# A change to a kernel

A Trainium2 kernel in raw Bass. Each change is traced through the code before it is run; then its result is given, and at the end why.

## The inputs

From the reference program:

~~~python
kernel_name = 'mk_conv_preact_d2_conv_nchw256_r2_e0f8a0'
~~~

The reference program's inputs, by name, type and shape:

~~~text
x: float32 [4, 128, 32, 32]
L0_conv_w_off: float32 [27, 128, 3, 3]
L0_conv_b_off: float32 [27]
L0_conv_weight: float32 [128, 128, 3, 3]
L0_conv_bias: float32 [128]
L0_conv_gamma: float32 [128]
L0_conv_beta: float32 [128]
L1_conv_w1: float32 [128, 128, 3, 3]
L1_conv_gamma1: float32 [128]
L1_conv_beta1: float32 [128]
L1_conv_w2: float32 [128, 128, 3, 3]
L1_conv_gamma2: float32 [128]
L1_conv_beta2: float32 [128]
~~~

## The kernel

This version passes the check below. Parts that the changes do not touch are left out, as marked.

~~~python
from contextlib import ExitStack
import concourse.bass as bass
from concourse import mybir
F32 = mybir.dt.float32
F32R = mybir.dt.float32r
I32 = mybir.dt.int32
ALU = mybir.AluOpType
ACT = mybir.ActivationFunctionType
AX = mybir.AxisListType
B, C, H, W = 4, 128, 32, 32
P = 128
K = 3
# ... lines 13 to 17 left out
BIG = 512
FOLDS = 4
REACH = 2
WR, WC = 6, 19
KW = WR * WC
# ... lines 23 to 25 left out
CH = (PAIRS + 1) // 2
CHUNKS = B * CH
# ... lines 28 to 32 left out
WROWS = 8
WGRPS = H // WROWS
SPECULATED = 3
RING = 2
ROWS = H + 2
PW = W + 2
# ... lines 39 to 41 left out
def build(nc, x, w_off, b_off, wd, bias, gamma, beta, w1, g1, be1, w2, g2, be2, out):
# ... lines 43 to 47 left out
    with ExitStack() as ctx:
        def sb(name, shape, dt=F32, of=None):
            return (of or ctx).enter_context(nc.sbuf_tensor(name, shape, dt))
        def sem(name):
            return ctx.enter_context(nc.semaphore(name))
        GN0, GN8, GN1, BN1, BN2 = range(5)
        xs = sb("xs", [P, B, HW])
        xb = sb("xb", [P, B, HW])
        xhi = sb("xhi", [P, RING * ROWS, PW], F32R)
# ... lines 57 to 67 left out
        vt = sb("vt", [P, 2, TAPS, KW])
# ... lines 69 to 90 left out
        st = sb("st", [P, 5, 2 * B, 6])
# ... lines 92 to 106 left out
        with ExitStack() as own:
# ... lines 108 to 114 left out
            vany = sb("vany", [P, 2, 4, P], F32, own)
            sany = sb("sany", [P, 2, 4, P], F32, own)
            bxf = sb("bxf", [P, TAPS], F32, own)
            byf = sb("byf", [P, NT, TAPS * TR], F32, own)
            colf = sb("colf", [P, W], F32, own)
            rowj = sb("rowj", [P, NT], F32, own)
        r1 = sb("r1", [P, B, HW])
        PS = ctx.enter_context(nc.psum_tensor("PS", [P, 2 * B, BIG], F32))
        OFF_PS = [PS[0:STACK, 4 + m, :] for m in range(4)]
        OM_PS = [PS[:, 4 + m, 0:4 * STACK].rearrange("p (j y c) -> p j y c", j=4, y=K) for m in range(4)]
        T_PS = [PS[:, 2 * m:2 * m + 2, :].rearrange("p a (k c) -> p (a k) c", c=P) for m in range(2)]
        S_PAIR = [PS[0:KW, u, :].rearrange("p (t n) -> p t n", n=P // 2) for u in range(2)]
        S_LAST = PS[0:KW, 2, 0:P]
        WD_PS = [PS[:, m, 0:K * P] for m in (6, 2, 3)]
        V_PS = [PS[:, 3 + 2 * u:5 + 2 * u, 0:2 * TAPS * HALF] for u in range(2)]
        O_PS = PS[:, 7, 0:WROWS * W]
        Q_PS = PS[:, 2, P:P + K * P]
        FZ_PS = [PS[:, m, 0:P] for m in range(2)]
        FO_PS = [PS[:, 2 + m, 0:P] for m in range(2)]
        x_half = [sem(f"x_half{h}") for h in range(2)]
        x_in = [sem(f"x_in{b}") for b in range(B)]
        woff_in, wd_in, w1_in, w2_in, vec_in, boff_in = (
            sem(n) for n in ("woff_in", "wd_in", "w1_in", "w2_in", "vec_in", "boff_in"))
        gps, consts, dch, pads, zeroed, tabs, tab_ok = (
            sem(n) for n in ("gps", "consts", "dch", "pads", "zeroed", "tabs", "tab_ok"))
        gn_in, gn_mean, gn_dev, gn_msq, gn_var, gn_std, gn_ok = (
            sem(n) for n in ("gn_in", "gn_mean", "gn_dev", "gn_msq", "gn_var", "gn_std", "gn_ok"))
        xhi_top, xhi_ok, xlo_ok, xlo_pool, xn_ok, xn_late = (
            sem(n) for n in ("xhi_top", "xhi_ok", "xlo_ok", "xlo_pool", "xn_ok", "xn_late"))
        xt_mm, xthi_ok, xtlo_ok, zpad_out = sem("xt_mm"), sem("xthi_ok"), sem("xtlo_ok"), sem("zpad_out")
        xt_out = [sem(f"xt_out{b}") for b in range(B)]
        patch_in = [sem(f"patch_in{i}") for i in range(PATCHES)]
        woff_t, woff_hi, woff_ok = sem("woff_t"), sem("woff_hi"), sem("woff_ok")
        wd_t, wd_hi, wd_ok = sem("wd_t"), sem("wd_hi"), sem("wd_ok")
        off_mm, off_tail, off_sum, off_t = (sem(n) for n in ("off_mm", "off_tail", "off_sum", "off_t"))
        rep_in = [sem(f"rep_in{b}") for b in range(B)]
        mask_ok, far_in, far_t, far_ok = (sem(n) for n in ("mask_ok", "far_in", "far_t", "far_ok"))
        hat_d, hat_a, hat_ok, rowm_ok, vt_ok = (sem(n) for n in ("hat_d", "hat_a", "hat_ok", "rowm_ok", "vt_ok"))
        s_mm, shi_ok, slo_ok = sem("s_mm"), sem("shi_ok"), sem("slo_ok")
        v_mm, vhi_ok, vlo_ok = sem("v_mm"), sem("vhi_ok"), sem("vlo_ok")
        o_mm, y_ok, y_done = sem("o_mm"), sem("y_ok"), sem("y_done")
        tern_fold, tern_ex, tern_in, tern_tr, tern_rd, tern_bc, tern_th, tern_c, tern_b, tern_ok = (
            sem(n) for n in ("tern_fold", "tern_ex", "tern_in", "tern_tr", "tern_rd", "tern_bc", "tern_th",
                             "tern_c", "tern_b", "tern_ok"))
        q_t, q_ok = sem("q_t"), sem("q_ok")
        f_om, f_pos, f_xn, f_xl, f_xw, f_zmm, f_z, f_v, f_s, f_mm, f_y, f_any = (
            sem(n) for n in ("f_om", "f_pos", "f_xn", "f_xl", "f_xw", "f_zmm", "f_z", "f_v", "f_s", "f_mm", "f_y", "f_any"))
        y_norm, x1_ok = sem("y_norm"), sem("x1_ok")
        c1_mm, c2_mm = sem("c1_mm"), sem("c2_mm")
        r1_first, r1_ok, r1hi_ok, r1lo_ok = (sem(n) for n in ("r1_first", "r1_ok", "r1hi_ok", "r1lo_ok"))
        f_scaled, f_relu, out_done = (sem(n) for n in ("f_scaled", "f_relu", "out_done"))
        out_ok = [sem(f"out_ok{n}") for n in range(2 * B)]
        POOL_CHUNKS = 3
        ACT_STORES = (4, 6)
        v_bias, v_gamma, v_beta, v_g1, v_be1, v_g2, v_be2 = (vec[:, i:i + 1] for i in range(7))
        def order(n, b):
            return {GN0: min(b, 2), GN8: 3 + 2 * b, GN1: 4 + 2 * b, BN1: 3 + 2 * B, BN2: 4 + 2 * B}[n]
        IN_LOOP = [(n, b) for b in range(B - 1) for n in (GN8, GN1) if (n, b) != (GN1, B - 2)]
        def images(n, b):
            return slice(b, B if n == GN0 and b == 2 else b + 1)
        def group_sums(n, b):
            at = images(n, b)
            if n == GN0:
                return PS[:, 7, at], PS[:, 7, B + at.start:B + at.stop]
            bank, col = (2, P) if (n, b) in IN_LOOP else (7, 0)
            col += 4 * (2 * b + (n == GN1))
            return PS[:, bank, col:col + 1], PS[:, bank, col + 2:col + 3]
        def scale_of(n, b):
            return nsm[:, n, 8, b:b + 1]
        def shift_of(n, b):
            return nsm[:, n, 9, b:b + 1]
# ... lines 186 to 190 left out
        def chunk(m, n):
            return m[:, n // 2, (n % 2) * BIG:(n % 2 + 1) * BIG]
        def ychunk(n):
            return plain(n // 2)[:, (n % 2) * BIG:(n % 2 + 1) * BIG]
        def chunk_rows(img, n):
            r = n // 2 % RING * ROWS + 1 + (n % 2) * (H // 2)
            return img[:, r:r + H // 2, 1:1 + W]
        def square(a):
            return a.rearrange("p (h w) -> p h w", w=W)
# ... lines 200 to 225 left out
        def v_parts(n, u):
# ... lines 227 to 233 left out
            else:
                slot = s % 16
# ... lines 236 to 243 left out
        def tap_out(m, h, k):
            r0, r1 = tap_rows(h, k)
            return square(m)[:, r0:r1, :]
        def tap_in(img, b, h, k):
            r0, r1 = tap_rows(h, k)
# ... lines 249 to 267 left out
        def _(sp):
            for h in range(2):
                sp.dma_start(chunk(xs, h), chunk(x_v, h)).then_inc(x_half[h], 16)
# ... lines 271 to 283 left out
            def replicate(b):
                sp.wait_ge(mask_ok, b + 1)
                for ky in range(1, K):
                    for src, dst, j in ((0, ky * GRP, 0), (P - ky * GRP, 0, 1)):
                        n = P - ky * GRP if j == 0 else ky * GRP
                        sp.dma_start(omr[dst:dst + n, b, K - 1 - ky, j:j + H // 4, :],
                                     omr[src:src + n, b, K - 1, 0:H // 4, :]).then_inc(rep_in[b], 16)
# ... lines 291 to 318 left out
            for n in range(2 * B):
                if n not in ACT_STORES:
                    sp.wait_ge(out_ok[n], 1)
                    sp.dma_start(chunk(out_v, n), ychunk(n)).then_inc(out_done, 16)
            sp.wait_ge(out_done, 16 * 2 * B)
        @block.gpsimd
        def _(pool):
# ... lines 326 to 344 left out
            for img in (xhi, xlo):
# ... lines 346 to 356 left out
            def fold_weights(i, level):
                n = C * TAPS >> level + 1
                if level == 0:
                    pool.wait_ge((w1_in, w2_in)[i], 16)
                else:
                    pool.wait_ge(tern_fold, FOLDS * i + level)
                src = fold[i] if level else wraw[i]
                g.tensor_tensor(fold[i][:, 0:n], src[:, 0:n], src[:, n:2 * n], ALU.add).then_inc(tern_fold, 1)
            def low_parts(b):
                pool.wait_ge(xn_ok, 1) if b == 0 else pool.wait_ge(xn_late, b - 1)
# ... lines 367 to 373 stand in the diff
                if n % CH == 0:
                    pool.wait_ge(rep_in[n // CH], 64)
                if n >= HATS:
                    pool.wait_ge(vt_ok, n - HATS + 1)
# ... lines 378 to 383 left out
            def outer(n):
                pool.wait_ge(hat_d, 2 * n + 2)
                pool.wait_ge(hat_ok, n + 1)
                if n >= 2:
                    pool.wait_ge(vt_ok, n - 1)
                g.tensor_tensor(rowm[:, n % 2, :, :].rearrange("p (y x) r -> p y x r", y=K),
                                hat_rows(n).rearrange("p (y x r) -> p y x r", y=K, x=K),
                                om_at(n, 2 * TAPS).unsqueeze(3).to_broadcast([P, K, K, WR]), ALU.mult).then_inc(rowm_ok, 1)
# ... lines 392 to 394 left out
                g.tensor_tensor(vt[:, n % 2, :, :].rearrange("p t (r j) -> p t r j", r=WR),
                                rowm[:, n % 2, :, :].unsqueeze(3).to_broadcast([P, TAPS, WR, WC]),
                                hat_cols(n).rearrange("p (t j) -> p t j", t=TAPS).unsqueeze(2)
                                .to_broadcast([P, TAPS, WR, WC]), ALU.mult).then_inc(vt_ok, 1)
# ... lines 399 to 414 stand in the diff
                pool.wait_ge(f_relu, n + 1)
                g.tensor_tensor(ychunk(n), ychunk(n), chunk(xs, n), ALU.add).then_inc(out_ok[n], 1)
        @block.tensor
        def _(pe):
# ... lines 419 to 422 left out
            for k in range(TAPS):
                last = t.transpose(PS[:, 0, k * OFFC:(k + 1) * OFFC], v[:, k, :], ident[0:OFFC, 0:OFFC])
            last.then_inc(woff_t, 1)
            def turn_deformable(m):
                if m == 0:
                    pe.wait_ge(wd_in, 16)
                v = wd_raw[:, :].rearrange("o (c k) -> o k c", k=TAPS)
                for k in range(K * m, K * m + K):
                    last = t.transpose(WD_PS[m][:, (k % K) * P:(k % K + 1) * P], v[:, k, :], ident[:, :])
                last.then_inc(wd_t, 1)
            def group_mean(n, b):
                pe.wait_ge(gn_in, order(n, b) + 1)
                t.matmul(group_sums(n, b)[0], (g16 if n == GN8 else g32)[:, :], mv[:, n, images(n, b), 0],
                         start=True, stop=True).then_inc(gn_mean, 1)
            def group_square(n, b):
                pe.wait_ge(gn_dev, order(n, b) + 1)
                t.matmul(group_sums(n, b)[1], (g16 if n == GN8 else g32)[:, :], nsm[:, n, 1, images(n, b)],
# ... lines 440 to 447 stand in the diff
                else:
                    pe.wait_ge(xn_late, b - 1)
                    pe.wait_ge(xtlo_ok, b - 1)
                if b == 1:
# ... lines 452 to 454 left out
                last.then_inc(xt_mm, 1)
            def offset_part(b, h, part):
                if (b, h, part) == (0, 0, 0):
# ... lines 458 to 467 stand in the diff
                    pe.wait_ge(gn_var, order(GN0, 2) + 1)
                if b >= 2:
                    pe.wait_ge(off_sum, 2 * b + h - 3)
                r = b % RING * ROWS + 1 + h * (H // 2)
                for kx, lo in PASSES[part]:
                    last = t.matmul(OFF_PS[(2 * b + h) % 4], woffT[:, lo, kx, :], (xhi, xlo)[part][:, r:r + H // 2, kx:kx + W],
                                    start=(part, lo, kx) == (0, 0, 0), stop=(part, kx) == (1, K - 1))
                    for sums, n, at in SUMS.get((b, h, part), ()):
                        if (kx, lo) == at:
                            sums(GN0, n)
                if part:
                    last.then_inc(off_mm, 1)
            PASSES = [[(kx, lo) for lo in range(2) for kx in range(K)], [(kx, 0) for kx in range(K)]]
            def turn_offsets(b):
# ... lines 482 to 484 left out
                for step in range(K):
                    if step:
                        pe.wait_ge(off_t, 2 * (K * b + step))
                    for j in range(4):
                        for half in range(2):
                            ky = (step + half) % K
                            at = slice(ky * GRP, ky * GRP + GRP)
                            r = 4 * (4 * half + j) + ky
# ... lines 493 to 508 stand in the diff
            offset_part(1, 0, 1)
            turn_image(1)
            offset_conv(1, 1)
            turn_image(2)
            offset_conv(2, 0)
            turn_offsets(1)
            turn_image(3)
            offset_conv(2, 1)
            offset_conv(3, 0)
            def turn_pairs_out(n):
                pe.wait_ge(vt_ok, n + 1)
# ... lines 520 to 523 left out
                for tap in range(first_taps(n)):
                    for u in range(pairs(n)):
                        at = slice(u * P // 2, (u + 1) * P // 2)
                        ins = t.transpose(S_PAIR[u][:, tap, :], vt[at, n % 2, tap, :], ident[at, at])
                        if tap == first_taps(n) - 1:
                            ins.then_inc(s_mm, 1 if pairs(n) == 2 else 3)
            def turn_last_out(n):
                if pairs(n) == 2:
                    if n:
                        pe.wait_ge(slo_ok, 3 * n)
                    t.transpose(S_LAST, vt[:, n % 2, TAPS - 1, :], ident[:, :]).then_inc(s_mm, 1)
            def sample(n, u):
# ... lines 536 to 544 left out
                hi, lo = (by_pair(m, n)[:, u, :, :].rearrange("k t (q w) -> k q t w", q=2) for m in (shi, slo))
# ... lines 546 to 554 left out
            def combine(b, k, piece):
# ... lines 556 to 561 left out
                for tap in PIECES[piece]:
                    ky, kx = K - 1 - tap // K, tap % K
                    s = (WROWS * k + ky) % 16
                    hi, lo = (m[:, s:s + WROWS, tap, :] for m in (vhi, vlo))
# ... lines 566 to 570 left out
            def far_turn():
                pe.wait_ge(far_in, 1)
                t.transpose(PS[0:1, 2, P:2 * P], far[:, B:B + 1], ident[:, :]).then_inc(far_t, 1)
# ... lines 574 to 588 left out
            def beside(n):
# ... lines 590 to 601 left out
                for b in range(B - 1):
                    for m, first in ((GN8, CH * (b + 1) + 3), (GN1, CH * (b + 2) + 1)):
# ... lines 604 to 606 left out
                        if (m, b) in IN_LOOP and n == first + 1:
                            group_square(m, b)
                            return gn_var, order(m, b) + 1
                return None
            def slot(n):
                if n >= 0:
                    sample(n, 0)
                if n == 0:
                    turn_offsets(B - 1)
                    turn_pairs_out(n + 2)
                    turn_last_out(n + 2)
                if piece_at(n, 0):
                    combine(*piece_at(n, 0))
                if n >= 0:
                    sample(n, 1)
                used = None
                if n > 0 and n + 1 < CHUNKS:
                    pe.wait_ge(slo_ok, 3 * n + 6)
                    used = beside(n)
                if n and n + 2 < CHUNKS:
                    turn_pairs_out(n + 2)
                if piece_at(n, 1):
                    combine(*piece_at(n, 1))
                if n and n + 2 < CHUNKS:
                    if used:
                        pe.wait_ge(*used)
# ... lines 633 to 640 stand in the diff
                    last.then_inc(done, 1)
            def convolutions():
                between = {(0, 0): [(group_mean, GN1, B - 2)],
                           (0, 1): [(group_square, GN1, B - 2), (group_mean, GN8, B - 1)],
                           (0, 2): [(group_square, GN8, B - 1)],
                           (1, 2): [(group_mean, GN1, B - 1)], (1, 3): [(group_square, GN1, B - 1)]}
                for b in range(B):
                    for m in range(4):
                        if (b, m) not in ((0, 0), (0, 1)):
                            conv_part(q1, b, m // 2, m % 2, c1_mm)
                        if b == 0 and m == 0:
                            continue
                        for sums, n, i in between.get((b, m - 1 if b == 0 else m), ()):
                            sums(n, i)
                for b in range(B):
                    for m in range(4):
# ... lines 657 to 664 stand in the diff
            near = pe.value_load(fari[0:1, 0:1], min_val=0, max_val=1)
            with pe.If(near == 1):
                for n in range(SPECULATED, CHUNKS):
                    slot(n)
                conv_part(q1, 0, 0, 0, c1_mm)
                for piece in range(1, len(PIECES)):
                    combine(B - 1, WGRPS - 1, piece)
                conv_part(q1, 0, 0, 1, c1_mm)
                pe.wait_ge(y_ok, WGRPS * B)
                convolutions()
            with pe.Else():
                t.matmul(O_PS, wdhi[:, 0, :], vhi[:, 0:WROWS, TAPS - 1, :], start=False, stop=True).then_inc(o_mm, 1)
                pe.wait_ge(shi_ok, 3 * (SPECULATED + 2))
                pe.wait_ge(vt_ok, SPECULATED + 4)
# ... lines 679 to 681 left out
                pe.sem_inc(s_mm, 3 * (CHUNKS - SPECULATED - 2))
                for b in range(B):
                    with pe.Fori(0, TAPS) as k:
                        it = b * TAPS + k
                        for j in range(NT):
# ... lines 687 to 689 left out
                            win = [xwin[:, part, j % 2, :, :].rearrange("p r w -> p (r w)") for part in range(2)]
# ... lines 691 to 705 left out
                pe.wait_ge(gn_var, order(*IN_LOOP[-1]) + 1)
# ... lines 707 to 715 left out
        def _(act):
# ... lines 717 to 724 left out
            a.activation(woff_part(0), woff_sum, ACT.Copy).then_inc(woff_hi, 1)
            def root(n, b):
                if n in (GN8, GN1):
                    act.wait_ge(gn_var, order(n, b) + 1)
                    a.activation(nsm[:, n, 3, images(n, b)], nsm[:, n, 2, images(n, b)], ACT.Sqrt).then_inc(gn_std, 1)
                    return
                if n in (BN1, BN2):
                    act.wait_ge(gn_in, order(n, b) + 1)
                    var = mv[:, n, 0:1, 1]
                else:
                    act.wait_ge(gn_msq, order(n, b) + 1)
                    var = group_sums(n, b)[1]
                a.activation(nsm[:, n, 3, images(n, b)], var, ACT.Sqrt, bias=eps[:, 0:1]).then_inc(gn_std, 1)
            def heads(n, b):
                act.wait_ge(gn_ok, order(n, b) + 1)
                if b >= RING:
                    act.wait_ge(off_mm if n == GN0 else c1_mm, 2 * (b - RING) + 2)
                parts = ((0, H // 2 + 1, xhi_top), (H // 2 + 1, H, xhi_ok)) if (n, b) == (GN0, 0) else ((0, H, xhi_ok),)
                for r0, r1, done in parts:
                    a.activation(inner(xhi, b)[:, r0:r1, :], square(xs[:, b, :])[:, r0:r1, :], ACT.Identity,
                                 bias=shift_of(n, b), scale=scale_of(n, b)).then_inc(done, 1)
            def whole(n, b):
                a.activation(plain(b), xs[:, b, :], ACT.Identity, bias=shift_of(n, b),
                             scale=scale_of(n, b)).then_inc(xn_ok, 1)
            def normalise_y(b):
                act.wait_ge(gn_ok, order(GN8, b) + 1)
                a.activation(plain(b), plain(b), ACT.Identity, bias=shift_of(GN8, b),
                             scale=scale_of(GN8, b)).then_inc(y_norm, 1)
# ... lines 753 to 761 left out
            def pixels_hi(b):
# ... lines 763 to 765 left out
                a.activation(xtt[:, b % 2, :, 0, :], T_PS[b % 2], ACT.Copy).then_inc(xthi_ok, 1)
# ... lines 767 to 776 left out
            def weights_hi(n):
# ... lines 778 to 780 left out
                for u in range(pairs(n)):
                    a.activation(by_pair(shi, n)[:, u, 0:first_taps(n), :], S_PAIR[u][:, 0:first_taps(n), :],
                                 ACT.Copy).then_inc(shi_ok, 1 if pairs(n) == 2 else 3)
                if pairs(n) == 2:
                    act.wait_ge(s_mm, 3 * n + 3)
                    a.activation(by_pair(shi, n)[:, :, TAPS - 1, :], S_LAST.rearrange("k (u p) -> k u p", u=2),
                                 ACT.Copy).then_inc(shi_ok, 1)
# ... lines 788 to 802 left out
            def copy_weights(i):
                act.wait_ge(q_t, i + 1)
                a.activation((q1, q2)[i // K][:, i % K * K:i % K * K + K, :],
                             Q_PS.rearrange("p (k o) -> p k o", k=K), ACT.Copy).then_inc(q_ok, 1)
            def beside(n):
                for b in range(B - 1):
# ... lines 809 to 816 left out
                    if b < B - 2 and n == CH * (b + 2) + 5:
                        whole(GN1, b)
# ... lines 819 to 822 left out
            def slot(n):
                if n >= 0:
                    sampled_hi(n, 0)
                if n + 4 < CHUNKS:
                    hats(n + 4)
                if ends_in(n):
                    output(*ends_in(n))
                if n in TURNS:
                    copy_weights(TURNS.index(n))
                if n >= 0:
                    sampled_hi(n, 1)
                if n + 2 < CHUNKS:
                    weights_hi(n + 2)
                beside(n)
            def finish():
                root(GN1, B - 2)
                root(GN8, B - 1)
                normalise_y(B - 1)
                heads(GN1, B - 2)
                whole(GN1, B - 2)
                root(GN1, B - 1)
                heads(GN1, B - 1)
# ... lines 845 to 852 stand in the diff
                    dst, src, done = ((chunk(r1, n), PS[:, n, :], r1_ok), (chunk_rows(xhi, n), square(PS[:, n, :]), r1hi_ok))[hi]
                    a.activation(dst, src, ACT.Relu, bias=shift_of(BN1, 0), scale=scale_of(BN1, 0)).then_inc(done, 1)
                root(BN2, 0)
                act.wait_ge(gn_ok, order(BN2, 0) + 1)
                for n in range(2 * B):
                    act.wait_ge(f_scaled, n + 1)
                    a.activation(ychunk(n), ychunk(n), ACT.Relu, bias=shift_of(BN2, 0)).then_inc(f_relu, 1)
                for n in ACT_STORES:
                    act.wait_ge(out_ok[n], 1)
                    act.dma_start(chunk(out_v, n), ychunk(n)).then_inc(out_done, 16)
            def deformable_hi(m):
                act.wait_ge(wd_t, m + 1)
                a.activation(wdhi[:, K * m:K * m + K, :], WD_PS[m].rearrange("p (k o) -> p k o", k=K),
# ... lines 866 to 873 stand in the diff
            heads(GN0, 1)
            whole(GN0, 1)
            tail(0)
            tail(1)
# ... lines 878 to 888 left out
            tail(4)
            hats(1)
            masks(1)
            pixels_hi(3)
# ... lines 893 to 900 stand in the diff
                slot(n)
                if n == 0:
                    masks(3)
            act.wait_ge(far_ok, 1)
            near = act.value_load(fari[0:1, 0:1], min_val=0, max_val=1)
            with act.If(near == 1):
                for n in range(SPECULATED, CHUNKS):
                    slot(n)
# ... lines 909 to 912 left out
            with act.Else():
                act.wait_ge(vt_ok, SPECULATED + 4)
                act.wait_ge(hat_d, 2 * SPECULATED + 10)
                act.wait_ge(o_mm, PIECES_SPECULATED + 1)
                act.sem_inc(hat_ok, CHUNKS - SPECULATED - 4)
# ... lines 918 to 920 left out
                for q in range(4):
                    for r in range(4):
                        a.activation(omu[q * GRP:(q + 1) * GRP, :, :].rearrange("p (m r) c -> p m r c", r=4)[:, :, r, :]
                                     .rearrange("p (b j) c -> p b j c", b=B),
                                     omr[r * GRP:(r + 1) * GRP, :, K - 1, 0:H // 4, :], ACT.Copy).then_inc(f_om, 1)
                act.sem_inc(f_z, 2)
                for b in range(B):
                    act.wait_ge(f_xw, b * TAPS * NT * 2) if b else None
                    a.activation(inner(xhi, 0), square(xs[:, b, :]), ACT.Identity, bias=shift_of(GN0, b),
                                 scale=scale_of(GN0, b)).then_inc(f_xn, 1)
                    a.activation(xnt[:, :], xs[:, b, :], ACT.Identity, bias=shift_of(GN0, b),
                                 scale=scale_of(GN0, b)).then_inc(f_xn, 1)
                    with act.Fori(0, TAPS) as k:
                        it = b * TAPS + k
                        for j in range(NT):
                            act.wait_ge(f_zmm, it * NT + j + 1)
                            act.wait_ge(f_mm, it * NT)
                            a.activation(zany[:, j * P:(j + 1) * P], FZ_PS[j % 2], ACT.Copy).then_inc(f_z, 1)
# ... lines 939 to 953 left out
        def _(dve):
            d = nc.vector
            steps = [0]
            def link(ins):
                steps[0] += 1
                ins.then_inc(dch, 1)
# ... lines 960 to 971 left out
            def deviation(n, b):
                s = small(n, b)
                dve.wait_ge(gn_mean, order(n, b) + 1)
# ... lines 975 to 977 left out
            def variance(n, b):
                s = small(n, b)
                if n in (BN1, BN2):
                    dve.wait_ge(gn_in, order(n, b) + 1)
                    d.tensor_scalar(s[4], mv[:, n, 0:1, 0], -1.0, None, ALU.mult)
                    d.tensor_scalar(s[7], mv[:, n, 0:1, 1], EPS, -0.5, ALU.add, ALU.mult).then_inc(gn_var, 1)
                elif n != GN0:
                    dve.wait_ge(gn_msq, order(n, b) + 1)
                    d.tensor_scalar(s[2], group_sums(n, b)[1], EPS, None, ALU.add)
                    d.tensor_scalar(s[7], group_sums(n, b)[1], EPS, -0.5, ALU.add, ALU.mult).then_inc(gn_var, 1)
            def scale_shift(n, b, weight=None, shift=None):
                s = small(n, b)
                dve.wait_ge(gn_std, order(n, b) + 1)
                if n == GN0:
                    d.tensor_scalar(s[7], group_sums(n, b)[1], EPS, -0.5, ALU.add, ALU.mult).then_inc(gn_var, 1)
# ... lines 993 to 997 left out
                elif weight is None:
                    link(d.scalar_tensor_tensor(out=s[1], in0=s[5], scalar=s[5], in1=s[7], op0=ALU.mult, op1=ALU.mult))
                else:
                    inverse = s[6]
                    d.scalar_tensor_tensor(out=s[1], in0=s[5], scalar=s[5], in1=s[7], op0=ALU.mult, op1=ALU.mult)
                    link(d.tensor_scalar(s[6], s[5], weight, None, ALU.mult))
                link(d.scalar_tensor_tensor(out=s[8], in0=s[1], scalar=1.5, in1=inverse, op0=ALU.add, op1=ALU.mult))
                if weight is None:
                    d.tensor_tensor(s[9], s[4], s[8], ALU.mult).then_inc(gn_ok, 1)
                else:
                    d.scalar_tensor_tensor(out=s[9], in0=s[4], scalar=s[8], in1=shift, op0=ALU.mult,
                                           op1=ALU.add).then_inc(gn_ok, 1)
            def half_stats(n, b, h):
                src = xs[:, b, :] if n != GN8 else plain(b)
                return d.bn_stats(st[:, n, 2 * b + h, :], src[:, h * BIG:(h + 1) * BIG])
            def image_stats(n, b, last=True, halves=(0, 1)):
                for h in halves:
                    if (n, b) == (GN0, 0):
                        dve.wait_ge(x_half[h], 16)
                    ins = half_stats(n, b, h)
                link(ins)
                ins = d.bn_aggr(mv[:, n, b, :], st[:, n, 2 * b:2 * b + 2, :])
                if last:
                    ins.then_inc(gn_in, 1)
            def stats_x1(b):
                dve.wait_ge(x1_ok, 2 * b + 2)
# ... lines 1024 to 1030 stand in the diff
                if m % 2 == 0:
                    dve.wait_ge((w1_in, w2_in)[i], 16)
                d.tensor_reduce(tw[:, 3 * i + 1 + m % 2:3 * i + 2 + m % 2], wraw[i][:, :], AX.X,
                                (ALU.max, ALU.min)[m % 2]).then_inc(tern_ex, 1)
            def weights_sums():
                dve.wait_ge(tern_fold, 2 * FOLDS)
                for i in range(2):
                    d.tensor_reduce(tw[:, 3 * i:3 * i + 1], fold[i][:, 0:C * TAPS >> FOLDS], AX.X, ALU.add)
                dve.wait_ge(tern_ex, 4)
                v = tw[:, 0:6].rearrange("p (i c) -> p i c", c=3)[:, :, 2]
                d.tensor_scalar(v, v, -1.0, None, ALU.mult).then_inc(tern_in, 1)
            def weights_reduce():
                dve.wait_ge(tern_tr, 1)
                d.tensor_reduce(tw[0:6, 6:7], Q_PS[0:6, 0:P], AX.X, ALU.add)
                link(d.tensor_reduce(tw[0:6, 7:8], Q_PS[0:6, 0:P], AX.X, ALU.max))
                d.tensor_scalar(tw[0:6, 8:14], ident[0:6, 0:6], tw[0:6, 6:7], None, ALU.mult)
                d.tensor_scalar(tw[0:6, 14:20], ident[0:6, 0:6], tw[0:6, 7:8], None, ALU.mult).then_inc(tern_rd, 1)
            def weights_thresholds():
# ... lines 1049 to 1051 left out
                d.tensor_scalar(mean, every[:, 0, :, 0], 1.0 / (C * C * TAPS), None, ALU.mult)
                link(d.tensor_scalar(low, every[:, 1, :, 2], -1.0, None, ALU.mult))
                d.tensor_tensor(top, every[:, 1, :, 1], mean, ALU.subtract)
                d.tensor_scalar(neg, mean, -1.0, None, ALU.mult)
# ... lines 1056 to 1081 left out
            def largest(b):
                dve.wait_ge(off_sum, 2 * b + 2)
                ins = d.tensor_reduce(far[:, b:b + 1], omr[:, b, K - 1, 0:H // 4, 0:2 * TAPS], AX.XY, ALU.max,
# ... lines 1085 to 1092 left out
            def weights_lo(n):
                for u in range(pairs(n)):
                    dve.wait_ge(shi_ok, 3 * n + (u + 1 if pairs(n) == 2 else 3))
                    src, hi, lo = (m[:, 0:first_taps(n), :] for m in (S_PAIR[u], by_pair(shi, n)[:, u, :, :], by_pair(slo, n)[:, u, :, :]))
                    d.tensor_tensor(lo, src, hi, ALU.subtract).then_inc(slo_ok, 1 if pairs(n) == 2 else 3)
# ... lines 1098 to 1108 left out
            def beside(n):
# ... lines 1110 to 1113 left out
                for b in range(B - 1):
# ... lines 1115 to 1119 left out
                    if b < B - 2:
                        if n == CH * (b + 2):
                            stats_x1(b)
                        if n == CH * (b + 2) + 3:
                            scale_shift(GN1, b)
                        if n == CH * (b + 2) + 6:
                            tails(GN1, b)
                if TERN <= n < TERN + 11 and n not in (TERN + 5, TERN + 6):
                    tern_step(n - TERN)
            def sums_read(n):
# ... lines 1130 to 1133 left out
                for b in range(B - 1):
                    for m, first in ((GN8, CH * (b + 1) + 3), (GN1, CH * (b + 2) + 1)):
                        if (m, b) in IN_LOOP and n == first:
                            deviation(m, b)
                        if (m, b) in IN_LOOP and n == first + 1:
                            variance(m, b)
            def slot(n):
                if n >= 0:
                    sampled_lo(n, 0)
                    sums_read(n)
                    sampled_lo(n, 1)
                if n + 2 < CHUNKS:
                    weights_lo(n + 2)
                beside(n)
# ... lines 1148 to 1156 stand in the diff
                scale_shift(GN8, B - 1, v_gamma, v_beta)
                dve.wait_ge(y_norm, B)
                d.tensor_tensor(xs[:, B - 1, :], xs[:, B - 1, :], plain(B - 1), ALU.add).then_inc(x1_ok, 2)
                stats_x1(B - 1)
                tails(GN1, B - 2)
                deviation(GN1, B - 1)
                variance(GN1, B - 1)
                scale_shift(GN1, B - 1)
                tails(GN1, B - 1)
                def conv_stats(n, done):
                    for m in range(2 * B):
                        dve.wait_ge(done, m + 1)
                        ins = d.bn_stats(st[:, n, m, :], PS[:, m, :])
                    link(ins)
                    d.bn_aggr(mv[:, n, 0, :], st[:, n, :, :]).then_inc(gn_in, 1)
                conv_stats(BN1, c1_mm)
# ... lines 1173 to 1184 stand in the diff
                scale_shift(BN2, 0, v_g2, v_be2)
                dve.wait_ge(gn_ok, order(BN2, 0) + 1)
                for n in range(2 * B):
                    d.scalar_tensor_tensor(out=ychunk(n), in0=PS[:, n, :], scalar=scale_of(BN2, 0), in1=chunk(r1, n),
                                           op0=ALU.mult, op1=ALU.add).then_inc(f_scaled, 1)
                for n in range(POOL_CHUNKS, 2 * B):
                    dve.wait_ge(f_relu, n + 1)
                    d.tensor_tensor(ychunk(n), ychunk(n), chunk(xs, n), ALU.add).then_inc(out_ok[n], 1)
# ... lines 1193 to 1199 left out
            link(d.scalar_tensor_tensor(out=cf[:, 0:1], in0=cf[:, 2:3], scalar=float(COL0[1]), in1=cf[:, 1:2],
                                        op0=ALU.mult, op1=ALU.subtract))
            d.tensor_scalar(ctab[:, :, :], ctab[:, :, :], cf[:, 0:1], None, ALU.add).then_inc(tab_ok, 1)
# ... lines 1203 to 1208 left out
            def deformable_lo(m):
                dve.wait_ge(wd_hi, m + 1)
                d.tensor_tensor(wdlo[:, K * m:K * m + K, :], WD_PS[m].rearrange("p (k o) -> p k o", k=K),
                                wdhi[:, K * m:K * m + K, :], ALU.subtract).then_inc(wd_ok, 1)
            def whole_late(b):
                dve.wait_ge(gn_ok, order(GN0, b) + 1)
# ... lines 1215 to 1224 stand in the diff
            deformable_lo(1)
            deviation(GN0, 2)
            tails(GN0, 1)
            def pixels_lo(b):
                dve.wait_ge(xthi_ok, b + 1)
                d.tensor_tensor(xtt[:, b % 2, :, 1, :], T_PS[b % 2], xtt[:, b % 2, :, 0, :], ALU.subtract).then_inc(xtlo_ok, 1)
            def offsets(n):
                dve.wait_ge(off_t, 2 * K * (n // 2 + 1))
                d.tensor_reduce(omr[:, n // 2, K - 1, 4 * (n % 2):4 * (n % 2) + 4, 0:OFFC],
                                OM_PS[n % 4][:, :, :, 0:OFFC].rearrange("p j y c -> p j c y"), AX.X, ALU.add).then_inc(off_sum, 1)
            dve.wait_ge(pads, 11)
            deformable_lo(2)
            pixels_lo(0)
            offsets(0)
            offsets(1)
# ... lines 1240 to 1248 stand in the diff
            pixels_lo(3)
            largest(1)
            slot(-2)
            offsets(4)
            offsets(5)
            largest(2)
            slot(-1)
# ... lines 1256 to 1258 left out
            for n in range(SPECULATED):
                slot(n)
# ... lines 1261 to 1263 left out
            with dve.If(near == 1):
                for n in range(SPECULATED, CHUNKS):
                    slot(n)
                finish()
                near_steps = steps[0]
            with dve.Else():
# ... lines 1270 to 1279 left out
                d.tensor_scalar(rowj[:, :], colf[:, 0:NT], float(TR), cf[:, 2:3], ALU.mult, ALU.add).then_inc(f_pos, 1)
# ... lines 1281 to 1295 left out
                for b in range(B):
                    d.tensor_scalar(plain(b), plain(b), v_bias, None, ALU.add).then_inc(f_pos, 1)
# ... lines 1298 to 1301 left out
                for b in range(B):
                    dve.wait_ge(f_xn, 2 * b + 2)
                    d.tensor_tensor(inner(xlo, 0), square(xnt[:, :]), inner(xhi, 0), ALU.subtract).then_inc(f_xl, 1)
                    dve.wait_ge(f_xl, b + 1)
                    with dve.Fori(0, TAPS) as k:
                        it = b * TAPS + k
                        done = [0]
                        def step(ins):
                            done[0] += 1
                            ins.then_inc(f_any, 1)
                            dve.wait_ge(f_any, it * 7 + 1 + done[0])
                        for j in range(NT):
# ... lines 1314 to 1317 left out
                            for part, src in enumerate((xhi, xlo)):
                                d.tensor_copy(xwin[:, part, j % 2, :, :],
                                              src[:, 1 + j * TR:1 + (j + 1) * TR, 1:1 + W]).then_inc(f_xw, 1)
# ... lines 1321 to 1331 left out
                        for pt in range(NT):
                            for half in range(2):
# ... lines 1334 to 1336 left out
                                d.tensor_tensor(vany[:, half, :, :].rearrange("p j (a w) -> p j a w", w=W),
                                                r_.unsqueeze(3).to_broadcast([P, 4, TR, W]),
                                                c_.unsqueeze(1).to_broadcast([P, 4, TR, W]), ALU.mult).then_inc(f_v, 1)
# ... lines 1340 to 1345 left out
                            d.tensor_tensor(y, y, FO_PS[pt % 2], ALU.add).then_inc(f_y, 1)
# ... lines 1347 to 1378 left out
~~~

## The check

Each version is built for the chip and then run in the instruction-level simulator with its race detector on. The run must end, and the outputs must be finite and agree with the reference within bounds. A version can fail by a data race, a semaphore race, a deadlock, NaN or inf, wrong values, a read of memory that it has not written, or a refusal by the build. The simulator fills memory that was never written with NaN and refuses most reads of bytes that still belong to an earlier tile.

## Change 1, to the kernel above

~~~diff
--- before.py
+++ after.py
@@ -367,7 +367,6 @@
                 pool.wait_ge(xhi_ok, b + 1)
                 g.tensor_tensor(inner(xlo, b), square(plain(b)), inner(xhi, b), ALU.subtract).then_inc(xlo_pool, 1)
             low_parts(0)
-            low_parts(2)
             def distances(n):
                 if n == 0:
                     pool.wait_ge(tab_ok, 2)
@@ -399,16 +398,16 @@
             def add_y(b, h):
                 pool.wait_ge(y_norm, b + 1)
                 g.tensor_tensor(chunk(xs, 2 * b + h), chunk(xs, 2 * b + h), ychunk(2 * b + h), ALU.add).then_inc(x1_ok, 1)
+            FOLDED = {-1: ((0, 0),), 0: ((0, 1), (0, 2)), 1: ((0, 3),), 2: ((1, 0),), 3: ((1, 1),), 4: ((1, 2), (1, 3))}
             for n in range(-5, CHUNKS):
                 if 0 <= n + 3 < CHUNKS:
                     outer(n + 3)
                 if n + 5 < CHUNKS:
                     distances(n + 5)
                 if n == -4:
-                    for level in range(FOLDS):
-                        fold_weights(0, level)
-                if 0 <= n < FOLDS:
-                    fold_weights(1, n)
+                    low_parts(3)
+                for i, level in FOLDED.get(n, ()):
+                    fold_weights(i, level)
                 if n >= CH and n % CH in (7, 8):
                     add_y(n // CH - 1, n % CH - 7)
             for n in range(POOL_CHUNKS):
@@ -440,8 +439,6 @@
                          start=True, stop=True).then_inc(gn_msq, 1)
             group_mean(GN0, 0)
             group_square(GN0, 0)
-            for m in range(K):
-                turn_deformable(m)
             def turn_image(b):
                 if b < 2:
                     pe.wait_ge(xn_ok, b + 1)
@@ -458,10 +455,10 @@
                     pe.wait_ge(xhi_top, 1)
                 elif not part:
                     pe.wait_ge(xhi_ok, b + 1)
-                elif b in (0, 2):
-                    pe.wait_ge(xlo_pool, b // 2 + 1)
+                elif b in (0, 3):
+                    pe.wait_ge(xlo_pool, b // 3 + 1)
                 else:
-                    pe.wait_ge(xlo_ok, b // 2 + 1)
+                    pe.wait_ge(xlo_ok, b)
                 if (b, h) == (1, 0):
                     pe.wait_ge(wd_ok, 1)
                 if (b, h) == (1, 1):
@@ -493,16 +490,21 @@
                             ins = t.transpose(OM_PS[(2 * b + half) % 4][:, j, ky, :], omc[at, b % 2, r * W:r * W + P], ident[at, at])
                             if j == 3:
                                 ins.then_inc(off_t, 1)
-            SUMS = {(0, 0, 0): ((group_mean, 1, (2, 0)), (group_square, 1, (1, 1))),
+            SUMS = {(0, 0, 0): ((group_mean, 1, (2, 0)),),
                     (1, 0, 0): ((group_mean, 2, (0, 0)), (group_square, 2, (2, 1)))}
             def offset_conv(b, h):
                 for part in range(2):
                     offset_part(b, h, part)
             pe.wait_ge(woff_ok, 1)
             pe.wait_ge(pads, 6)
-            for part in range(2):
-                for h in range(2):
-                    offset_part(0, h, part)
+            offset_part(0, 0, 0)
+            for m in range(2):
+                turn_deformable(m)
+            group_square(GN0, 1)
+            turn_deformable(2)
+            offset_part(0, 1, 0)
+            for h in range(2):
+                offset_part(0, h, 1)
             turn_image(0)
             offset_part(1, 0, 0)
             turn_offsets(0)
@@ -633,8 +635,13 @@
                     turn_last_out(n + 2)
             def conv_part(q, b, h, part, done):
                 src, ready = ((xhi, xhi_ok), (xlo, xlo_ok))[part] if done is c1_mm else ((xhi, r1hi_ok), (xlo, r1lo_ok))[part]
-                pe.wait_ge(ready, (B, 2)[part] + b + 1 if done is c1_mm else 2 * b + h + 1 + (h == 0))
+                if done is c1_mm:
+                    pe.wait_ge(ready, (B, 2)[part] + b + 1)
+                else:
+                    pe.wait_ge(ready, 2 * b + h + 1 + (h == 0 and (b, part) != (0, 0)))
                 for i, k in enumerate(TAP_ORDER[part]):
+                    if done is c2_mm and (b, h, part, k) == (0, 0, 0, 2 * K):
+                        pe.wait_ge(r1hi_ok, 2)
                     last = t.matmul(tap_out(PS[:, 2 * b + h, :], h, k), q[:, k, :], tap_in(src, b, h, k),
                                     start=(i == 0 and part == 0), stop=(i == TAPS - 1 and part == 1))
                 if part:
@@ -657,8 +664,9 @@
                         conv_part(q2, b, m // 2, m % 2, c2_mm)
             slot(-2)
             turn_offsets(2)
-            offset_conv(3, 1)
+            offset_part(3, 1, 0)
             slot(-1)
+            offset_part(3, 1, 1)
             for n in range(SPECULATED):
                 slot(n)
             pe.wait_ge(far_ok, 1)
@@ -845,8 +853,8 @@
                 whole(GN1, B - 1)
                 root(BN1, 0)
                 act.wait_ge(gn_ok, order(BN1, 0) + 1)
-                for n, hi in [(1, 1), (0, 1), (1, 0)] + [(n, hi) for n in range(2, 2 * B) for hi in (1, 0)]:
-                    if (n, hi) == (0, 1):
+                for n, hi in [(0, 1), (1, 1), (0, 0)] + [(n, hi) for n in range(2, 2 * B) for hi in (1, 0)]:
+                    if (n, hi) == (1, 1):
                         act.wait_ge(r1_first, 1)
                     if hi and n // 2 >= RING:
                         act.wait_ge(c2_mm, 2 * (n // 2 - RING) + 2)
@@ -866,8 +874,8 @@
                              ACT.Copy).then_inc(wd_hi, 1)
             root(GN0, 0)
             heads(GN0, 0)
+            whole(GN0, 0)
             deformable_hi(0)
-            whole(GN0, 0)
             deformable_hi(1)
             root(GN0, 1)
             deformable_hi(2)
@@ -893,8 +901,8 @@
             tail(5)
             tail(6)
             slot(-2)
+            slot(-1)
             tail(7)
-            slot(-1)
             masks(2)
             act.wait_ge(vec_in, 7 * 16)
             for n in range(SPECULATED):
@@ -1024,7 +1032,7 @@
                 image_stats(GN1, b)
             def tails(n, b):
                 dve.wait_ge(xhi_ok, (B if n == GN1 else 0) + b + 1)
-                dve.wait_ge(xn_late, b - 1) if (n, b) == (GN0, B - 1) else dve.wait_ge(xn_ok, (2 if n == GN1 else 0) + b + 1)
+                dve.wait_ge(xn_late, b - 1) if (n, b) == (GN0, 2) else dve.wait_ge(xn_ok, (2 if n == GN1 else 0) + b + 1)
                 d.tensor_tensor(inner(xlo, b), square(plain(b)), inner(xhi, b), ALU.subtract).then_inc(xlo_ok, 1)
             def weights_extreme(m):
                 i = m // 2
@@ -1148,9 +1156,9 @@
             def finish():
                 stats_x1(B - 2)
                 deviation(GN1, B - 2)
-                variance(GN1, B - 2)
                 dve.wait_ge(y_done, 1)
                 image_stats(GN8, B - 1, halves=(1,))
+                variance(GN1, B - 2)
                 scale_shift(GN1, B - 2)
                 deviation(GN8, B - 1)
                 variance(GN8, B - 1)
@@ -1173,12 +1181,12 @@
                 variance(BN1, 0)
                 scale_shift(BN1, 0, v_g1, v_be1)
                 dve.wait_ge(gn_ok, order(BN1, 0) + 1)
-                d.tensor_scalar(chunk(r1, 0), PS[:, 0, :], scale_of(BN1, 0), shift_of(BN1, 0), ALU.mult, ALU.add).then_inc(r1_first, 1)
+                d.tensor_scalar(chunk(r1, 1), PS[:, 1, :], scale_of(BN1, 0), shift_of(BN1, 0), ALU.mult, ALU.add).then_inc(r1_first, 1)
                 dve.wait_ge(r1_first, 1)
-                d.tensor_scalar(chunk(r1, 0), chunk(r1, 0), 0.0, None, ALU.max).then_inc(r1_first, 1)
-                for n in range(2 * B):
-                    dve.wait_ge(r1_ok, n) if n else dve.wait_ge(r1_first, 2)
-                    dve.wait_ge(r1hi_ok, n + 1 + (n == 0))
+                d.tensor_scalar(chunk(r1, 1), chunk(r1, 1), 0.0, None, ALU.max).then_inc(r1_first, 1)
+                for n in [1, 0] + list(range(2, 2 * B)):
+                    dve.wait_ge(r1_ok, max(n, 1)) if n != 1 else dve.wait_ge(r1_first, 2)
+                    dve.wait_ge(r1hi_ok, n + 1)
                     d.tensor_tensor(chunk_rows(xlo, n), square(chunk(r1, n)), chunk_rows(xhi, n), ALU.subtract).then_inc(r1lo_ok, 1)
                 conv_stats(BN2, c2_mm)
                 variance(BN2, 0)
@@ -1215,10 +1223,10 @@
                 d.tensor_scalar(plain(b), xs[:, b, :], scale_of(GN0, b), shift_of(GN0, b), ALU.mult, ALU.add).then_inc(xn_late, 1)
             dve.wait_ge(x_in[1], 16)
             image_stats(GN0, 1)
-            deformable_lo(0)
             deviation(GN0, 1)
             dve.wait_ge(x_in[2], 16)
             image_stats(GN0, 2, last=False)
+            deformable_lo(0)
             scale_shift(GN0, 1)
             dve.wait_ge(x_in[3], 16)
             image_stats(GN0, 3)
@@ -1240,9 +1248,9 @@
             scale_shift(GN0, 2)
             whole_late(2)
             pixels_lo(1)
+            tails(GN0, 2)
             whole_late(3)
             largest(0)
-            tails(GN0, 3)
             pixels_lo(2)
             offsets(2)
             offsets(3)
~~~

### Trace

1. The diff, hunk by hunk.
 - Pool: `low_parts(2)` goes and `low_parts(3)` comes at n == -4 (xlo slot 1, `xlo_pool`). `FOLDED` respreads `fold_weights` (`tern_fold`).
 - PE: `turn_deformable` (banks 6, 2, 3) moves behind `offset_part(0, 0, 0)`. `group_square(GN0, 1)` leaves `SUMS` (bank 7). The waits on `xlo_pool` and `xlo_ok` are renumbered.
 - PE: `conv_part` for c2 starts (0,0,0) on a smaller `r1hi_ok`, with a second wait at tap 2K. `offset_conv(3, 1)` is split around `slot(-1)`.
 - ACT: the BN1 outputs of chunks 0 and 1 swap order (banks 0, 1, r1, xhi). `whole(GN0, 0)` moves up, and `slot(-1)` goes before `tail(7)`.
 - DVE: `tails(GN0, 2)` replaces `tails(GN0, 3)`. `variance(GN1, B - 2)` and `deformable_lo(0)` move. `r1_first` now handles chunk 1 (bank 1), and the xlo loop runs 1, 0, 2...

2. xlo ring. Does `low_parts(3)` overwrite slot 1 while PE still reads image 1? It waits `xhi_ok` 4. `heads(GN0, 3)` raises that after `off_mm >= 2*(3-2)+2 = 4`, and `off_mm` rises only after part 1 of each half, so (1,0) and (1,1) are both done. `tails(GN0, 2)` waits `xhi_ok` 3, behind `off_mm` 2, so slot 0 is free. Its source `plain(2)` is covered by `xn_late` 1, and `plain(3)` for Pool by `xn_late` 2. This closes.

3. Counts. `xlo_ok` is 1 after image 1 and 2 after image 2, and PE waits `xlo_ok, b` for b = 1, 2. `xlo_pool` is 1 for image 0 and 2 for image 3, and PE waits `b // 3 + 1`, which is 1 and 2. The c1 wait `2 + b + 1` on `xlo_ok` still matches two GN0 increments.

4. Can `low_parts(3)` at n = -4 block Pool for ever? It needs `whole_late(3)` on DVE and `off_mm` 4. Ahead of it on Pool stand `distances(0)` and `distances(1)`. Image 1's offset convolution needs `xlo_ok` 1 and nothing from `outer`. DVE reaches `whole_late(3)` after `tails(GN0, 2)`, which needs `heads(GN0, 2)`, so `gn_ok` 3 from the `scale_shift(GN0, 2)` above it. No cycle shows in the printed lines; part of the ACT order is left out.

5. `FOLDED`: (0,0) at -1, (0,1) and (0,2) at 0, (0,3) at 1, (1,0) at 2, (1,1) at 3, (1,2) and (1,3) at 4. All eight are present, and each level above 0 waits `FOLDS * i + level`: 1, 2, 3, then 5, 6, 7. DVE waits for 8. The value of `TERN` is left out.

6. `turn_deformable`. `WD_PS[0]` is bank 6, which `offset_part(1, 0, 0)` writes later behind `wd_ok` 1. Banks 2 and 3 do not meet the open groups in banks 4 and 5. For the cycle question: PE does turns 0 and 1, then waits `gn_dev` 2. DVE does `deviation(GN0, 1)` after `gn_mean` 2, which PE gave inside `offset_part(0, 0, 0)`. ACT does hi 0, hi 1, then `root(GN0, 1)` on `gn_msq` 2, then hi 2. DVE's `deformable_lo(0)` waits `wd_hi` 1. Every wait is met by something issued earlier.

7. Bank 7. `group_square(GN0, 1)` writes after `deviation(GN0, 1)` has read the mean. `group_mean(GN0, 2)` waits `gn_in` 3, issued by DVE after `scale_shift(GN0, 1)` has read its variance. Ordered.

8. The end of BN1. ACT's list is now (0,1), (1,1), (0,0), then (2,1), (2,0), ... Entry (n, 1) reads `PS[:, n, :]`, writes xhi and raises `r1hi_ok`. Entry (n, 0) reads `PS[:, n, :]` again, writes `chunk(r1, n)` and raises `r1_ok`. So bank 0 is read twice by ACT: first in (0,1), and in third place in (0,0). Before (1,1) ACT also waits `r1_first` 1 from DVE.

9. What lets PE write bank 0? The second convolution's destination is `tap_out(PS[:, 2 * b + h, :], h, k)`, so (0,0,0) writes bank 0 with `start` on its first matmul. Its wait is `2 * b + h + 1 + (h == 0 and (b, part) != (0, 0))` = 0 + 0 + 1 + 0 = 1. `r1hi_ok` 1 comes from (0,1) alone. PE therefore begins bank 0 while ACT has still to do (1,1) and (0,0).

10. Does the mid-group wait help? `pe.wait_ge(r1hi_ok, 2)` at k = 6 covers (1,1), not (0,0), whose increment goes to `r1_ok`; matmuls before tap 6 have written by then anyway. PE never waits `r1_ok` directly. Its indirect route is `r1lo_ok`, since DVE waits `r1_ok` 1 before chunk 0's xlo, but PE takes that only at (0,0,1), after all of part 0 has written bank 0. In the version before, the wait was 2, ACT's bank 0 entry (0,1) was the second increment and DVE's read of bank 0 preceded it through `r1_first`, so every reader was covered. That cover is gone.

11. For comparison, later chunks. Bank 2b's (2b,0) stands before (2b+1,1), so `r1hi_ok` 2b+2 covers it. Bank 2b+1's is covered through `r1lo_ok`. Bank 1: DVE's read precedes (1,1) by `r1_first`, and `r1lo_ok` 2 precedes (0,1,0). Only bank 0 is open. The order inside `TAP_ORDER[0]` is left out, so whether taps 7 and 8 follow tap 6 is not settled; the finding does not need it.

12. DVE's xlo loop: n = 1 waits `r1_first` 2 and `r1hi_ok` 2; n = 0 waits `r1_ok` 1; n = 2 waits `r1_ok` 2. With `r1_ok` from (0,0), (2,0), ... these match. The moved `variance(GN1, B - 2)` waits `gn_msq`, which PE gives at its `between` entry (0,1), after `gn_dev`. No cycle shows.

13. Weighing. Steps 8 to 10 leave PE's write of bank 0 unordered with ACT's `chunk(r1, 0)` read. The Trainium skill's PSUM page says the hardware does not arbitrate two engines on one bank and quadrant. The values of r1 would suffer too, but the unordered pair is met first by the race detector. Nothing earlier in the run shows a fault. The forecast is a data race on PSUM bank 0.

Verdict before the run: it fails with a data race (chance of passing: 4 in 100).

### Result

The version failed with a data race.

~~~text
PsumBankConflict: PSUM bank conflict (core 0): DVE READ(PS) and the earlier PE WRITE(PS) both use PSUM bank 7, partitions 0-31, and nothing orders them: the earlier instruction is PE instruction #1693 and engine DVE is only synchronized with PE instructions through #1692.
Prior Instruction I-2952 :  PE Matmult wait:S[gn_in]>=10 out=[dt.float32@PS_set+3608:[[4096, 128], [1, 1]]] in=[dt.float32@mv_set+14:[[40, 128], [2, 1]], dt.float32@g16_set:[[128, 128], [1, 128]]] start_tensor_calc=True stop_tensor_calc=True tile_size=(128, 128) tile_position=(0, 0)  update:S[gn_mean]++1
Current Instruction I-6307 : DVE TensorScalarPtr wait:S[gn_msq]>=9 out=[dt.float32@nsm_set+90:[[200, 128], [1, 1]]] in=[dt.float32@PS_set+3606:[[4096, 128], [1, 1]], 0.00001] op0=AluOpType.add reverse0=False op1=AluOpType.bypass reverse1=False apply_transpose=False is_tensor_scalar_addr=False is_scalar_tensor_tensor=False is_tensor_tensor_scan=False negate_second_output=False 
~~~

## Trying a fix

DVE's read is `variance(GN1, B - 2)`: `gn_msq` 9, bank 7 column 22. PE's unordered write is `group_mean(GN8, B - 1)`: `gn_in` 10, column 24. The moved `variance` now follows `image_stats`, whose `bn_aggr` gives that tenth `gn_in`, so PE may write beside the read. Step 12 asked only about a cycle. The repair must raise `gn_in` after the read; splitting `image_stats` keeps its `bn_stats` early, as the change wanted. Steps 8 to 10 found a second fault of this kind: the second convolution starts in bank 0 on `r1hi_ok` 1 while ACT's (0, 0) has yet to read it. `r1_ok` 1 must come first. ACT takes (0, 0) before (1, 1) so that this wait does not include chunk 1.

~~~diff
--- before.py
+++ after.py
@@ -640,4 +640,6 @@
                 else:
                     pe.wait_ge(ready, 2 * b + h + 1 + (h == 0 and (b, part) != (0, 0)))
+                    if (b, h, part) == (0, 0, 0):
+                        pe.wait_ge(r1_ok, 1)
                 for i, k in enumerate(TAP_ORDER[part]):
                     if done is c2_mm and (b, h, part, k) == (0, 0, 0, 2 * K):
@@ -854,5 +856,5 @@
                 root(BN1, 0)
                 act.wait_ge(gn_ok, order(BN1, 0) + 1)
-                for n, hi in [(0, 1), (1, 1), (0, 0)] + [(n, hi) for n in range(2, 2 * B) for hi in (1, 0)]:
+                for n, hi in [(0, 1), (0, 0), (1, 1)] + [(n, hi) for n in range(2, 2 * B) for hi in (1, 0)]:
                     if (n, hi) == (1, 1):
                         act.wait_ge(r1_first, 1)
@@ -1158,6 +1160,7 @@
                 deviation(GN1, B - 2)
                 dve.wait_ge(y_done, 1)
-                image_stats(GN8, B - 1, halves=(1,))
+                link(half_stats(GN8, B - 1, 1))
                 variance(GN1, B - 2)
+                d.bn_aggr(mv[:, GN8, B - 1, :], st[:, GN8, 2 * B - 2:2 * B, :]).then_inc(gn_in, 1)
                 scale_shift(GN1, B - 2)
                 deviation(GN8, B - 1)
~~~

The tenth `gn_in` now follows both bank 7 reads, and PE gives `gn_msq` 9 before it waits for that tenth, so no cycle arises. The count of `link` calls is unchanged. PE enters bank 0 only after both ACT reads; `r1_ok` still reaches 7 and `r1hi_ok` 8. The remaining risk is `TAP_ORDER[0]`, left out: a tap 7 or 8 ahead of tap 6 would read chunk 1's row too early. Passing is likely. Chance of passing: 85 in 100.

The patched version passed the check.

The run confirms that the `bn_aggr` placed after `variance` closes the bank 7 race, and that the bank 0 edits bring no fault the check sees; the patched version was not run on a chip. The patch cures the race and keeps `bn_stats` early. It gives up the second convolution's start after ACT's first entry, now two entries, and puts (1, 1) one later. The bank 0 edits were not tested alone. The try's "The repair must raise `gn_in` after the read" is too strict: a wait by PE on `gn_var` 9 before `group_mean(GN8, B - 1)` would order the pair too.

## Why change 1 failed

The rule that decides comes from the message and the Trainium skill's PSUM page: two engines on one bank and quadrant collide even at different columns, and the hardware does not arbitrate. Before the change, the place of `variance` ahead of `image_stats` was what kept its reads before the mean. A chip could thus raise `PSUM_COLLISION` and return wrong data (not run).

The trace in hindsight. The forecast named the right kind of failure by another pair: steps 8 to 10 led to bank 0, while the run stopped at bank 7. Step 12 met the guilty line but never asked what the old place of `variance` had ordered. Step 13 is false in "Nothing earlier in the run shows a fault" and in "the unordered pair is met first by the race detector": the bank 7 pair is met earlier. The bank 0 pair holds on the printed lines (wait 0 + 0 + 1 + 0 = 1, with ACT's `(0, 0)` read still to come), but no run showed it, since the patched version mends both pairs at once. Step 10's "matmuls before tap 6" rests on `TAP_ORDER`, left out.

To carry over. When an engine's PSUM read or write moves past an instruction that raises a semaphore, list which other engines' reads and writes of the same bank and quadrant, at any column, were ordered by that semaphore, directly or through others, because the old position may have been their only order.
